# Start-up rework: tensor-engine warm-up matmuls during the first gather, and a later hand-over from the first batch tile to the second

A Trainium2 kernel in raw Bass, reviewed for correctness before it was run.

## The reference

~~~python
import numpy as np
import jax
import jax.numpy as jnp
def _softmax(x, axis=-1):
    return jax.nn.softmax(x, axis=axis)
def _gelu(x):
    return jax.nn.gelu(x, approximate=True)
def _silu(x):
    return jax.nn.silu(x)
def _sigmoid(x):
    return jax.nn.sigmoid(x)
def _layernorm(x, axis=-1, eps=1e-05):
    m = jnp.mean(x, axis=axis, keepdims=True)
    v = jnp.var(x, axis=axis, keepdims=True)
    return (x - m) / jnp.sqrt(v + eps)
def _scatter_add(tgt, idx, src, axis=0):
    return tgt.at[idx].add(src)
def _segment_sum(src, seg, n):
    return jax.ops.segment_sum(src, seg, n)
kernel_name = 'mk_dlrm_tower_d1_rec_r8_d1eba5'
def setup_inputs(seed: int=0):
    np.random.seed(seed)
    _w = jnp.asarray
    def _rec_inputs():
        import jax
        import jax.numpy as jnp
        _tk = jax.random.key(seed)
        dense_ctx = jax.random.normal(jax.random.fold_in(_tk, 190), (1024, 16), jnp.float32)
        ids = jnp.stack([jax.random.randint(jax.random.fold_in(_tk, 200 + f), (1024,), 0, v, jnp.int32) for f, v in enumerate([125000, 125000, 1250, 1250, 1000, 12500, 1000, 1000, 1000, 1250, 12500, 125000, 1250, 12500, 1250, 1000, 1250, 1250, 125000, 125000, 12500, 1000, 1000, 1250, 12500, 12500, 12500, 1250, 1250, 12500, 1250, 125000, 12500, 1250, 1250, 12500, 1000, 1000, 1250])], axis=1)
        tbl_0 = 0.05 * jax.random.normal(jax.random.fold_in(_tk, 500 + 0), (125000, 32), jnp.float32)
        tbl_1 = 0.05 * jax.random.normal(jax.random.fold_in(_tk, 500 + 1), (125000, 32), jnp.float32)
        tbl_2 = 0.05 * jax.random.normal(jax.random.fold_in(_tk, 500 + 2), (1250, 32), jnp.float32)
        tbl_3 = 0.05 * jax.random.normal(jax.random.fold_in(_tk, 500 + 3), (1250, 32), jnp.float32)
        tbl_4 = 0.05 * jax.random.normal(jax.random.fold_in(_tk, 500 + 4), (1000, 32), jnp.float32)
        tbl_5 = 0.05 * jax.random.normal(jax.random.fold_in(_tk, 500 + 5), (12500, 32), jnp.float32)
        tbl_6 = 0.05 * jax.random.normal(jax.random.fold_in(_tk, 500 + 6), (1000, 32), jnp.float32)
        tbl_7 = 0.05 * jax.random.normal(jax.random.fold_in(_tk, 500 + 7), (1000, 32), jnp.float32)
        tbl_8 = 0.05 * jax.random.normal(jax.random.fold_in(_tk, 500 + 8), (1000, 32), jnp.float32)
        tbl_9 = 0.05 * jax.random.normal(jax.random.fold_in(_tk, 500 + 9), (1250, 32), jnp.float32)
        tbl_10 = 0.05 * jax.random.normal(jax.random.fold_in(_tk, 500 + 10), (12500, 32), jnp.float32)
        tbl_11 = 0.05 * jax.random.normal(jax.random.fold_in(_tk, 500 + 11), (125000, 32), jnp.float32)
        tbl_12 = 0.05 * jax.random.normal(jax.random.fold_in(_tk, 500 + 12), (1250, 32), jnp.float32)
        tbl_13 = 0.05 * jax.random.normal(jax.random.fold_in(_tk, 500 + 13), (12500, 32), jnp.float32)
        tbl_14 = 0.05 * jax.random.normal(jax.random.fold_in(_tk, 500 + 14), (1250, 32), jnp.float32)
        tbl_15 = 0.05 * jax.random.normal(jax.random.fold_in(_tk, 500 + 15), (1000, 32), jnp.float32)
        tbl_16 = 0.05 * jax.random.normal(jax.random.fold_in(_tk, 500 + 16), (1250, 32), jnp.float32)
        tbl_17 = 0.05 * jax.random.normal(jax.random.fold_in(_tk, 500 + 17), (1250, 32), jnp.float32)
        tbl_18 = 0.05 * jax.random.normal(jax.random.fold_in(_tk, 500 + 18), (125000, 32), jnp.float32)
        tbl_19 = 0.05 * jax.random.normal(jax.random.fold_in(_tk, 500 + 19), (125000, 32), jnp.float32)
        tbl_20 = 0.05 * jax.random.normal(jax.random.fold_in(_tk, 500 + 20), (12500, 32), jnp.float32)
        tbl_21 = 0.05 * jax.random.normal(jax.random.fold_in(_tk, 500 + 21), (1000, 32), jnp.float32)
        tbl_22 = 0.05 * jax.random.normal(jax.random.fold_in(_tk, 500 + 22), (1000, 32), jnp.float32)
        tbl_23 = 0.05 * jax.random.normal(jax.random.fold_in(_tk, 500 + 23), (1250, 32), jnp.float32)
        tbl_24 = 0.05 * jax.random.normal(jax.random.fold_in(_tk, 500 + 24), (12500, 32), jnp.float32)
        tbl_25 = 0.05 * jax.random.normal(jax.random.fold_in(_tk, 500 + 25), (12500, 32), jnp.float32)
        tbl_26 = 0.05 * jax.random.normal(jax.random.fold_in(_tk, 500 + 26), (12500, 32), jnp.float32)
        tbl_27 = 0.05 * jax.random.normal(jax.random.fold_in(_tk, 500 + 27), (1250, 32), jnp.float32)
        tbl_28 = 0.05 * jax.random.normal(jax.random.fold_in(_tk, 500 + 28), (1250, 32), jnp.float32)
        tbl_29 = 0.05 * jax.random.normal(jax.random.fold_in(_tk, 500 + 29), (12500, 32), jnp.float32)
        tbl_30 = 0.05 * jax.random.normal(jax.random.fold_in(_tk, 500 + 30), (1250, 32), jnp.float32)
        tbl_31 = 0.05 * jax.random.normal(jax.random.fold_in(_tk, 500 + 31), (125000, 32), jnp.float32)
        tbl_32 = 0.05 * jax.random.normal(jax.random.fold_in(_tk, 500 + 32), (12500, 32), jnp.float32)
        tbl_33 = 0.05 * jax.random.normal(jax.random.fold_in(_tk, 500 + 33), (1250, 32), jnp.float32)
        tbl_34 = 0.05 * jax.random.normal(jax.random.fold_in(_tk, 500 + 34), (1250, 32), jnp.float32)
        tbl_35 = 0.05 * jax.random.normal(jax.random.fold_in(_tk, 500 + 35), (12500, 32), jnp.float32)
        tbl_36 = 0.05 * jax.random.normal(jax.random.fold_in(_tk, 500 + 36), (1000, 32), jnp.float32)
        tbl_37 = 0.05 * jax.random.normal(jax.random.fold_in(_tk, 500 + 37), (1000, 32), jnp.float32)
        tbl_38 = 0.05 * jax.random.normal(jax.random.fold_in(_tk, 500 + 38), (1250, 32), jnp.float32)
        _rk = jax.random.fold_in(_tk, 7)
        W_top1 = 0.0693375 * jax.random.normal(jax.random.fold_in(_tk, 801), (208, 512), jnp.float32)
        W_top2 = 0.0441942 * jax.random.normal(jax.random.fold_in(_tk, 802), (512, 256), jnp.float32)
        W_top3 = 0.0625 * jax.random.normal(jax.random.fold_in(_tk, 803), (256, 1), jnp.float32)
        b_top1 = jnp.zeros((512,), jnp.float32)
        b_top2 = jnp.zeros((256,), jnp.float32)
        return (dense_ctx, ids, tbl_0, tbl_1, tbl_2, tbl_3, tbl_4, tbl_5, tbl_6, tbl_7, tbl_8, tbl_9, tbl_10, tbl_11, tbl_12, tbl_13, tbl_14, tbl_15, tbl_16, tbl_17, tbl_18, tbl_19, tbl_20, tbl_21, tbl_22, tbl_23, tbl_24, tbl_25, tbl_26, tbl_27, tbl_28, tbl_29, tbl_30, tbl_31, tbl_32, tbl_33, tbl_34, tbl_35, tbl_36, tbl_37, tbl_38, W_top1, b_top1, W_top2, b_top2, W_top3)
    dense_ctx, ids, tbl_0, tbl_1, tbl_2, tbl_3, tbl_4, tbl_5, tbl_6, tbl_7, tbl_8, tbl_9, tbl_10, tbl_11, tbl_12, tbl_13, tbl_14, tbl_15, tbl_16, tbl_17, tbl_18, tbl_19, tbl_20, tbl_21, tbl_22, tbl_23, tbl_24, tbl_25, tbl_26, tbl_27, tbl_28, tbl_29, tbl_30, tbl_31, tbl_32, tbl_33, tbl_34, tbl_35, tbl_36, tbl_37, tbl_38, W_top1, b_top1, W_top2, b_top2, W_top3 = _rec_inputs()
    def _L0_rec_setup():
        import jax, jax.numpy as jnp
        import numpy as np
        LAYER_SIZES = (128, 128)
        def _cin_layer(h0, h, W):
            F0, Fi = (h0.shape[1], h.shape[1])
            K = W.shape[1]
            Wr = W.reshape(F0, Fi, K)
            return jnp.einsum('bid,bjd,ijk->bkd', h0, h, Wr)
        key = jax.random.key(seed)
        k1, k2, k3 = jax.random.split(key, 3)
        B, F0, D = (256, 39, 32)
        F1 = LAYER_SIZES[0] // 2
        x = jax.random.normal(k1, (B, F0, D), dtype=jnp.float32)
        W1 = jax.random.normal(k2, (F0 * F0, LAYER_SIZES[0]), dtype=jnp.float32) * 0.05
        W2 = jax.random.normal(k3, (F0 * F1, LAYER_SIZES[1]), dtype=jnp.float32) * 0.05
        return {'x': x, 'W1': W1, 'W2': W2}
    _L0_rec_all = _L0_rec_setup()
    _L0_rec_in = {k: v for k, v in _L0_rec_all.items() if k in ('W1', 'W2')}
    del _L0_rec_all
    return {'dense_ctx': dense_ctx, 'ids': ids, 'tbl_0': tbl_0, 'tbl_1': tbl_1, 'tbl_2': tbl_2, 'tbl_3': tbl_3, 'tbl_4': tbl_4, 'tbl_5': tbl_5, 'tbl_6': tbl_6, 'tbl_7': tbl_7, 'tbl_8': tbl_8, 'tbl_9': tbl_9, 'tbl_10': tbl_10, 'tbl_11': tbl_11, 'tbl_12': tbl_12, 'tbl_13': tbl_13, 'tbl_14': tbl_14, 'tbl_15': tbl_15, 'tbl_16': tbl_16, 'tbl_17': tbl_17, 'tbl_18': tbl_18, 'tbl_19': tbl_19, 'tbl_20': tbl_20, 'tbl_21': tbl_21, 'tbl_22': tbl_22, 'tbl_23': tbl_23, 'tbl_24': tbl_24, 'tbl_25': tbl_25, 'tbl_26': tbl_26, 'tbl_27': tbl_27, 'tbl_28': tbl_28, 'tbl_29': tbl_29, 'tbl_30': tbl_30, 'tbl_31': tbl_31, 'tbl_32': tbl_32, 'tbl_33': tbl_33, 'tbl_34': tbl_34, 'tbl_35': tbl_35, 'tbl_36': tbl_36, 'tbl_37': tbl_37, 'tbl_38': tbl_38, 'W_top1': W_top1, 'b_top1': b_top1, 'W_top2': W_top2, 'b_top2': b_top2, 'W_top3': W_top3, 'L0_rec_W1': _L0_rec_in['W1'], 'L0_rec_W2': _L0_rec_in['W2']}
def reference(dense_ctx, ids, tbl_0, tbl_1, tbl_2, tbl_3, tbl_4, tbl_5, tbl_6, tbl_7, tbl_8, tbl_9, tbl_10, tbl_11, tbl_12, tbl_13, tbl_14, tbl_15, tbl_16, tbl_17, tbl_18, tbl_19, tbl_20, tbl_21, tbl_22, tbl_23, tbl_24, tbl_25, tbl_26, tbl_27, tbl_28, tbl_29, tbl_30, tbl_31, tbl_32, tbl_33, tbl_34, tbl_35, tbl_36, tbl_37, tbl_38, W_top1, b_top1, W_top2, b_top2, W_top3, L0_rec_W1, L0_rec_W2):
    import jax
    import jax.numpy as jnp
    def _L0_rec_ref(x, W1, W2):
        import jax, jax.numpy as jnp
        import numpy as np
        LAYER_SIZES = (128, 128)
        def _cin_layer(h0, h, W):
            F0, Fi = (h0.shape[1], h.shape[1])
            K = W.shape[1]
            Wr = W.reshape(F0, Fi, K)
            return jnp.einsum('bid,bjd,ijk->bkd', h0, h, Wr)
        conv1 = _cin_layer(x, x, W1)
        half = LAYER_SIZES[0] // 2
        hidden1 = conv1[:, :half, :]
        final1 = conv1[:, half:, :]
        conv2 = _cin_layer(x, hidden1, W2)
        final = jnp.concatenate([final1, conv2], axis=1)
        return jnp.sum(final, axis=2)
    e = jnp.stack([tbl_0[ids[:, 0]], tbl_1[ids[:, 1]], tbl_2[ids[:, 2]], tbl_3[ids[:, 3]], tbl_4[ids[:, 4]], tbl_5[ids[:, 5]], tbl_6[ids[:, 6]], tbl_7[ids[:, 7]], tbl_8[ids[:, 8]], tbl_9[ids[:, 9]], tbl_10[ids[:, 10]], tbl_11[ids[:, 11]], tbl_12[ids[:, 12]], tbl_13[ids[:, 13]], tbl_14[ids[:, 14]], tbl_15[ids[:, 15]], tbl_16[ids[:, 16]], tbl_17[ids[:, 17]], tbl_18[ids[:, 18]], tbl_19[ids[:, 19]], tbl_20[ids[:, 20]], tbl_21[ids[:, 21]], tbl_22[ids[:, 22]], tbl_23[ids[:, 23]], tbl_24[ids[:, 24]], tbl_25[ids[:, 25]], tbl_26[ids[:, 26]], tbl_27[ids[:, 27]], tbl_28[ids[:, 28]], tbl_29[ids[:, 29]], tbl_30[ids[:, 30]], tbl_31[ids[:, 31]], tbl_32[ids[:, 32]], tbl_33[ids[:, 33]], tbl_34[ids[:, 34]], tbl_35[ids[:, 35]], tbl_36[ids[:, 36]], tbl_37[ids[:, 37]], tbl_38[ids[:, 38]]], axis=1)
    z = _L0_rec_ref(e, L0_rec_W1, L0_rec_W2)
    z = z.reshape(z.shape[0], -1)
    h = jnp.concatenate([z, dense_ctx], axis=1)
    h = jnp.maximum(h @ W_top1 + b_top1, 0.0)
    h = jnp.maximum(h @ W_top2 + b_top2, 0.0)
    y = h @ W_top3
    return y
_drawn_inputs = setup_inputs
def setup_inputs(seed=0):
    import zlib
    import numpy as np
    out = dict(_drawn_inputs(seed))
    spreads = {'b_top1': (0.0, 0.1), 'b_top2': (0.0, 0.1)}
    factors = {'tbl_0': 4.905,
     'tbl_1': 4.732,
     'tbl_2': 4.813,
     'tbl_3': 4.895,
     'tbl_4': 4.904,
     'tbl_5': 4.576,
     'tbl_6': 4.772,
     'tbl_7': 4.643,
     'tbl_8': 4.739,
     'tbl_9': 4.788,
     'tbl_10': 5.009,
     'tbl_11': 4.558,
     'tbl_12': 4.825,
     'tbl_13': 4.652,
     'tbl_14': 4.351,
     'tbl_15': 4.97,
     'tbl_16': 4.579,
     'tbl_17': 4.671,
     'tbl_18': 4.933,
     'tbl_19': 5.077,
     'tbl_20': 4.946,
     'tbl_21': 4.907,
     'tbl_22': 4.789,
     'tbl_23': 5.068,
     'tbl_24': 4.375,
     'tbl_25': 4.741,
     'tbl_26': 4.801,
     'tbl_27': 4.497,
     'tbl_28': 4.911,
     'tbl_29': 4.67,
     'tbl_30': 4.33,
     'tbl_31': 4.583,
     'tbl_32': 4.905,
     'tbl_33': 4.392,
     'tbl_34': 4.878,
     'tbl_35': 4.853,
     'tbl_36': 5.121,
     'tbl_37': 4.575,
     'tbl_38': 4.634,
     'L0_rec_W2': 5.796}
    for name, (base, spread) in spreads.items():
        noise = np.random.default_rng([zlib.crc32(name.encode()), seed]).standard_normal(out[name].shape)
        drawn = base * np.exp(spread * noise) if base else spread * noise
        out[name] = jnp.asarray(drawn.astype(out[name].dtype))
    for name, factor in factors.items():
        out[name] = (out[name] * factor).astype(out[name].dtype)
    return out
~~~

## The kernel before

This version passed the check below.

~~~python
def build(nc, dense_ctx, ids, tables, w1a, w1b, select, ident, w1, w2, wt1, bt1, wt2, bt2, wt3, out):
    from contextlib import ExitStack
    import concourse.bass as bass
    from concourse import mybir
    FP32 = mybir.dt.float32
    BF16 = mybir.dt.bfloat16
    I32 = mybir.dt.int32
    ALU = mybir.AluOpType
    ACT = mybir.ActivationFunctionType
    BATCH, F = ids.shape
    D = tables[0].shape[1]
    NCTX = dense_ctx.shape[1]
    K1 = w1.shape[1]
    HID = K1 // 2
    FIN1 = K1 - HID
    K2 = w2.shape[1]
    M1, M2 = wt2.shape
    ROWS = select.shape[0]
    NP = w1a.shape[1]
    P = 128
    G4 = P // D
    TB = P
    NTB = BATCH // TB
    TILES = TB // G4
    BLK = 8
    QB = TILES // BLK
    HALF = 512
    TH = HALF // P
    NH = BATCH // HALF
    TPH = NTB // NH
    ILO = (F + 1) // 2
    IHI = F - ILO
    THIRD = F // 3
    GPACK = [(0, F, 2 * THIRD), (64, 2 * THIRD, THIRD), (96, THIRD, 0)]
    GROWS = 96 + THIRD
    HXW = HID + F
    FILLS = [(0, 3), (3, 6), (6, 8)]
    NF = len(FILLS)
    NZ = 2 * NP
    BY_B0, BY_B1, SELF, BY_B2 = range(4)
    NG = 4
    Z_OF = [0, 4, 8, 10]
    ROOM = [0, 4, 0, 8]
    ROOM_AFTER = [-1, -2, 1, 0]
    WEIGHTS = [(1, 2), (3, 4), (0,), (5, 6)]
    MC1, MC2 = M1 // P, M2 // P
    NM = 2 + MC1 + MC2 + 1
    Z_FREE, MAIN_FREE, A_FREE, PG_FREE = 4, NG, 2, 2 + 2 * NF
    with ExitStack() as ctx:
        def sb(name, shape, dt=FP32):
            return ctx.enter_context(nc.sbuf_tensor(name, shape, dt))
        def pb(name):
            return ctx.enter_context(nc.psum_tensor(name, [P, 512], FP32))
        def sem(name):
            return ctx.enter_context(nc.semaphore(name))
        ids_sb = sb("ids_sb", [P, NTB, F], I32)
        idx = sb("idx", [P, F], I32)
        ident_f = sb("ident_f", [P, P])
        ident_b = sb("ident_b", [P, P], BF16)
        sel = sb("sel", [ROWS, 5 * ROWS], BF16)
        w1s = sb("w1s", [ROWS, NP, HID])
        w2f = sb("w2f", [P, ILO, K2])
        w1f = sb("w1f", [GROWS, THIRD, FIN1])
        wt1c = sb("wt1c", [K2, M1])
        wt1f = sb("wt1f", [FIN1 + NCTX, M1])
        wt2_sb = sb("wt2_sb", [P, MC1, M2])
        wt3_sb = sb("wt3_sb", [P, MC2])
        bt1_sb = sb("bt1_sb", [P, MC1])
        bt2_sb = sb("bt2_sb", [P, MC2])
        ctx_sb = sb("ctx_sb", [P, NTB, NCTX])
        gath = sb("gath", [P, F, D])
        xT = sb("xT", [P, F, TILES])
        resid = sb("resid", [P, BLK, F])
        parts = sb("parts", [P, 2, BLK, ROWS], BF16)
        xs = sb("xs", [ROWS, 2, 2 * HALF], BF16)
        hx = sb("hx", [P, QB, BLK, HXW])
        xblk = sb("xblk", [P, QB, BLK, G4, F])
        opA = sb("opA", [ROWS, 2, 2, 2, HALF])
        z = sb("z", [ROWS, 3 * 4, HALF])
        h_sb = sb("h_sb", [P, HALF])
        pq = sb("pq", [P, ILO, HALF])
        gq = sb("gq", [GROWS, THIRD, HALF])
        f1_sb = sb("f1_sb", [FIN1 + NCTX, HALF])
        rows_sb = sb("rows_sb", [FIN1 + NCTX, BATCH])
        ctxT = rows_sb[FIN1:, :]
        y_sb = rows_sb[0:1, :]
        w1a_sb = pq[0:ROWS, 8, 0:NP * HID].rearrange("p (n k) -> p n k", n=NP)
        w1b_sb = pq[0:ROWS, 9, 0:NP * HID].rearrange("p (n k) -> p n k", n=NP)
        sel_f = pq[0:ROWS, 10:12, :].rearrange("p a n -> p (a n)")[:, 0:5 * ROWS]
        w1f_swap = pq[0:64 + THIRD, 12:14, :].rearrange("p a n -> p (a n)")[:, 0:THIRD * FIN1].rearrange("p (s k) -> p s k", k=FIN1)
        gath_first = pq[:, 14:17, :].rearrange("p a n -> p (a n)")[:, 0:F * D].rearrange("p (f d) -> p f d", d=D)
        r1 = pq[:, 0:MC1, :]
        r2 = pq[:, MC1:MC1 + MC2, :]
        c2_sb = pq[0:K2, MC1 + MC2, :]
        bank_T = pb("bank_T")
        bank_A = [pb("bank_A0"), pb("bank_A1")]
        bank_B = [pb("bank_B0"), pb("bank_B1")]
        bank_H = pb("bank_H")
        bank_G = [pb("bank_G0"), pb("bank_G1")]
        partsT_ps = bank_T[:, :].bitcast(BF16)
        s_ids = sem("s_ids")
        s_sel = sem("s_sel")
        s_ident = sem("s_ident")
        s_w1 = sem("s_w1")
        s_ctx = sem("s_ctx")
        s_wfin = sem("s_wfin")
        s_w1f = sem("s_w1f")
        s_wmlp = sem("s_wmlp")
        s_gath0 = sem("s_gath0")
        s_gath = sem("s_gath")
        s_out = sem("s_out")
        s_const = sem("s_const")
        s_clear = sem("s_clear")
        s_xT = sem("s_xT")
        s_resid = sem("s_resid")
        s_low = sem("s_low")
        s_z = sem("s_z")
        s_idx = sem("s_idx")
        s_issue = sem("s_issue")
        s_high = sem("s_high")
        s_mid = sem("s_mid")
        s_xcopy = sem("s_xcopy")
        s_xs = sem("s_xs")
        s_opA = sem("s_opA")
        s_h = sem("s_h")
        s_hT = sem("s_hT")
        s_pgc = sem("s_pgc")
        s_ctxT = sem("s_ctxT")
        s_fc = sem("s_fc")
        s_ctxps = sem("s_ctxps")
        s_partsT = sem("s_partsT")
        s_A = sem("s_A")
        s_B = sem("s_B")
        s_main = sem("s_main")
        s_ht = sem("s_ht")
        s_pg = sem("s_pg")
        s_fin = sem("s_fin")
        block = ctx.enter_context(nc.Block())
        @block.sync
        def _(sp):
            sp.dma_start(ids_sb[:, :, :], ids.rearrange("(t p) f -> p t f", p=P)).then_inc(s_ids, 16)
            sp.dma_start(ident_f[:, :], ident).then_inc(s_ident, 16)
            sp.dma_start(sel_f[:, :], select).then_inc(s_sel, 16)
            sp.dma_start(w1a_sb[:, :, :], w1a).then_inc(s_w1, 16)
            sp.dma_start(w1b_sb[:, :, :], w1b).then_inc(s_w1, 16)
            sp.dma_start(ctx_sb[:, :, :], dense_ctx.rearrange("(t p) c -> p t c", p=P)).then_inc(s_ctx, 16)
            w2v = w2.rearrange("(i j) m -> j i m", j=HID)
            sp.wait_ge(s_clear, 1)
            sp.dma_start(w2f[0:HID, :, :], w2v[:, 0:ILO, :]).then_inc(s_wfin, 16)
            sp.dma_start(w2f[HID:P, 0:IHI, :], w2v[:, ILO:F, :]).then_inc(s_wfin, 16)
            w1v = w1.rearrange("(c i) k -> c i k", i=F)
            for p0, n, i0 in GPACK:
                sp.dma_start(w1f[p0:p0 + n, :, :], w1v[0:n, i0:i0 + THIRD, HID:K1]).then_inc(s_w1f, 16)
            w1t = w1.rearrange("(i c) k -> c i k", c=F)
            for p0, n, i0 in GPACK[:2]:
                sp.dma_start(w1f_swap[p0:p0 + i0, :, :], w1t[0:i0, i0:i0 + THIRD, HID:K1]).then_inc(s_w1f, 16)
            sp.dma_start(wt1c[:, :], wt1[FIN1:FIN1 + K2, :]).then_inc(s_wmlp, 16)
            sp.dma_start(wt1f[0:FIN1, :], wt1[0:FIN1, :]).then_inc(s_wmlp, 16)
            sp.dma_start(wt1f[FIN1:, :], wt1[FIN1 + K2:, :]).then_inc(s_wmlp, 16)
            sp.dma_start(wt2_sb[:, :, :], wt2.rearrange("(c p) m -> p c m", p=P)).then_inc(s_wmlp, 16)
            with nc.allow_non_contiguous_dma("three small vectors"):
                sp.dma_start(wt3_sb[:, :], wt3.rearrange("(c p) o -> p (c o)", p=P)).then_inc(s_wmlp, 16)
                sp.dma_start(bt1_sb[:, :], bt1.rearrange("(c p) -> p c", p=P)).then_inc(s_wmlp, 16)
                sp.dma_start(bt2_sb[:, :], bt2.rearrange("(c p) -> p c", p=P)).then_inc(s_wmlp, 16)
            sp.wait_ge(s_fc, NM * (NH + 1))
            sp.dma_start(out.rearrange("b o -> o b"), y_sb[:, :]).then_inc(s_out, 16)
            sp.wait_ge(s_out, 16)
        @block.gpsimd
        def _(pool):
            def gather(dst, indices, signal):
                for f in range(F):
                    pool.indirect_dma_start(
                        out=dst[:, f, :], out_offset=None, in_=tables[f],
                        in_offset=bass.IndirectOffsetOnAxis(ap=indices[:, f:f + 1], axis=0)).then_inc(signal, 16)
            pool.wait_ge(s_ids, 16)
            pool.sem_inc(s_issue, 1)
            gather(gath_first, ids_sb[:, 0, :], s_gath0)
            with pool.Fori(1, NTB) as t:
                with pool.If(t > 1):
                    pool.wait_ge(s_xT, t)
                nc.gpsimd.tensor_copy(idx[:, :], ids_sb[:, bass.ds(t, 1), :].rearrange("p a f -> p (a f)")).then_inc(s_idx, 1)
                pool.wait_ge(s_idx, t)
                pool.sem_inc(s_issue, 1)
                gather(gath, idx, s_gath)
        def x_tiles(q):
            return xT[:, :, q * BLK:(q + 1) * BLK].rearrange("p f t -> p t f")
        def part(q, n):
            return parts[:, q % 2, :, n * F:(n + 1) * F]
        @block.vector
        def _(dve):
            dve.wait_ge(s_ident, 16)
            nc.vector.tensor_copy(ident_b[:, :], ident_f[:, :])
            dve.wait_ge(s_sel, 16)
            nc.vector.tensor_copy(sel[:, :], sel_f[:, :])
            dve.wait_ge(s_w1, 32)
            nc.vector.tensor_tensor(w1s[:, :, :], w1a_sb[:, :, :], w1b_sb[:, :, :], ALU.add).then_inc(s_const, 1)
            nc.vector.memset(xblk[:, :, :, :, :], 0.0)
            nc.vector.memset(gq[:, :, :], 0.0)
            nc.vector.memset(w1f[:, :, :], 0.0)
            nc.vector.memset(w2f[HID:P, IHI:ILO, :], 0.0)
            nc.vector.memset(pq[HID:P, IHI:ILO, :], 0.0).then_inc(s_clear, 1)
            dve.wait_ge(s_w1f, 16 * 5)
            for n, (p0, _, i0) in enumerate(GPACK[:2]):
                nc.vector.tensor_tensor(w1f[p0:p0 + i0, :, :], w1f[p0:p0 + i0, :, :], w1f_swap[p0:p0 + i0, :, :],
                                        ALU.add).then_inc(s_const, 1)
            def transpose_tile(src):
                nc.vector.transpose(xT[:, :, :].rearrange("p f t -> p (f t)"),
                                    src.rearrange("p f d -> p (f d)")).then_inc(s_xT, 1)
            def residual(k, q):
                dve.wait_ge(s_high, k + 1)
                if not (isinstance(k, int) and k == 0):
                    dve.wait_ge(s_low, k)
                nc.vector.tensor_tensor(resid[:, :, :], x_tiles(q), part(q, 0), ALU.subtract).then_inc(s_resid, 1)
            def low_part(k, q):
                dve.wait_ge(s_mid, k + 1)
                nc.vector.tensor_tensor(part(q, 2), resid[:, :, :], part(q, 1), ALU.subtract).then_inc(s_low, 1)
            def products(k, q, group):
                a = opA[:, q % 2, :, :, :]
                dve.wait_ge(s_main, NG * k + ROOM_AFTER[group] + MAIN_FREE)
                for h in range(2):
                    if group == SELF:
                        nc.vector.tensor_tensor(z[:, ROOM[group] + h, :], a[:, 0, h, :], a[:, 1, h, :], ALU.mult).then_inc(s_z, 1)
                        continue
                    v = (BY_B0, BY_B1, BY_B2).index(group)
                    dve.wait_ge(s_B, 6 * k + 2 * v + h + 1)
                    for u in range(2):
                        if v == 0:
                            dve.wait_ge(s_opA, 4 * k + A_FREE + 2 * u + h + 1)
                        nc.vector.tensor_tensor(z[:, ROOM[group] + 2 * h + u, :], a[:, u, h, :],
                                                bank_B[h][0:ROWS, :], ALU.mult).then_inc(s_z, 1)
            dve.wait_ge(s_gath0, 16 * F)
            transpose_tile(gath_first)
            for q in range(2):
                dve.wait_ge(s_xT, 1)
                nc.vector.tensor_copy(part(q, 0), x_tiles(q)).then_inc(s_high, 1)
                residual(q, q)
                dve.wait_ge(s_resid, q + 1)
                nc.vector.tensor_copy(part(q, 1), resid[:, :, :]).then_inc(s_mid, 1)
                low_part(q, q)
            with dve.Fori(0, NTB) as t:
                for q in range(QB):
                    k = t * QB + q
                    q2 = (q + 2) % QB
                    products(k, q, BY_B0)
                    if q == 2:
                        with dve.If(t < NTB - 1):
                            dve.wait_ge(s_xcopy, k + 2)
                            dve.wait_ge(s_gath, (t + 1) * (16 * F))
                            transpose_tile(gath[:, :, :])
                    products(k, q, BY_B1)
                    products(k, q, SELF)
                    if q < 2:
                        residual(k + 2, q2)
                    else:
                        with dve.If(t < NTB - 1):
                            residual(k + 2, q2)
                    products(k, q, BY_B2)
                    if q < 2:
                        low_part(k + 2, q2)
                    else:
                        with dve.If(t < NTB - 1):
                            low_part(k + 2, q2)
        @block.scalar
        def _(act):
            act.sem_inc(s_opA, A_FREE)
            act.sem_inc(s_h, 1)
            act.sem_inc(s_hT, 1)
            act.sem_inc(s_pgc, PG_FREE)
            act.sem_inc(s_fc, NM)
            def copy(dst, src):
                return nc.scalar.activation(dst, src, ACT.Copy)
            def high_part(q):
                copy(part(q, 0), x_tiles(q)).then_inc(s_high, 1)
            def mid_part(k, q):
                act.wait_ge(s_resid, k + 1)
                copy(part(q, 1), resid[:, :, :]).then_inc(s_mid, 1)
            def place_x(q):
                copy(hx[:, q, :, HID:HXW], x_tiles(q))
                for g in range(G4):
                    rows = slice(g * D, (g + 1) * D)
                    last = copy(xblk[rows, q, :, g, :], x_tiles(q)[rows])
                last.then_inc(s_xcopy, 1)
            def copy_parts(k, q):
                act.wait_ge(s_partsT, k + 1)
                copy(xs[:, q % 2, :], partsT_ps[0:ROWS, :]).then_inc(s_xs, 1)
            def copy_A(k, q, u):
                for h in range(2):
                    act.wait_ge(s_A, 4 * k + 2 * u + h + 1)
                    copy(opA[:, q % 2, u, h, :], bank_A[h][0:ROWS, :]).then_inc(s_opA, 1)
            def copy_hidden(k):
                act.wait_ge(s_main, NG * (k + 1) + MAIN_FREE)
                act.wait_ge(s_ht, k + 1)
                copy(h_sb[:, :], bank_H[:, :]).then_inc(s_h, 1)
            def copy_hiddenT(k, q):
                act.wait_ge(s_ht, k + 2)
                copy(hx[:, q, :, 0:HID].rearrange("p (g t) c -> p t g c", g=2),
                     bank_T[:, :].rearrange("p (t g c) -> p t g c", t=TH, g=2)).then_inc(s_hT, 1)
            def copy_pg(k, q, i, j):
                t0, t1 = FILLS[j]
                act.wait_ge(s_pg, NF * (k + 2) + j + 1)
                src = bank_G[(NF * q + j) % 2][:, 0:(t1 - t0) * G4 * F].rearrange("p (t g f) -> p f g t", g=G4, f=F)
                def col(dst):
                    view = dst.rearrange("p f (i g t) -> p f i g t", i=TPH, g=G4)
                    view = view[:, :, bass.ds(i, 1), :, q * BLK + t0:q * BLK + t1]
                    return view.rearrange("p f i g t -> p f (i g) t")
                copy(col(pq[0:HID, :, :]), src[0:HID, 0:ILO])
                copy(col(pq[HID:P, 0:IHI, :]), src[0:HID, ILO:F])
                for p0, n, i0 in GPACK:
                    last = copy(col(gq[p0:p0 + n, :, :]), src[HID:HID + n, i0:i0 + THIRD])
                last.then_inc(s_pgc, 1)
            for n in range(2):
                act.wait_ge(s_ctxps, n + 1)
                copy(ctxT[:, n * 512:(n + 1) * 512], bank_G[n][0:NCTX, :]).then_inc(s_ctxT, 1)
            copy_parts(0, 0)
            copy_A(0, 0, 0)
            copy_A(0, 0, 1)
            act.wait_ge(s_clear, 1)
            place_x(0)
            place_x(1)
            act.wait_ge(s_low, 2)
            with act.Fori(0, NH) as hb:
                with act.Fori(0, TPH) as i:
                    t = hb * TPH + i
                    before = nc.s_assert_within(i - 1, 0, TPH - 1, skip_runtime_bounds_check_because="used where i > 0")
                    for q in range(QB):
                        k = t * QB + q
                        q_1, qn, q2 = (q - 1) % QB, (q + 1) % QB, (q + 2) % QB
                        def finish_before():
                            copy_hidden(k - 1)
                            if q == 0 or q >= 2:
                                copy_pg(k - 2, q2, i if q >= 2 else before, 1)
                            else:
                                with act.If(i > 0):
                                    copy_pg(k - 2, q2, before, 1)
                            copy_hiddenT(k - 1, q_1)
                            if q == 0 or q >= 2:
                                copy_pg(k - 2, q2, i if q >= 2 else before, 2)
                            else:
                                with act.If(i > 0):
                                    copy_pg(k - 2, q2, before, 2)
                        def split_ahead():
                            act.wait_ge(s_partsT, k + 1)
                            high_part(q2)
                        def copy_operands(ahead):
                            copy_A(k + 1, qn, 0)
                            if ahead:
                                mid_part(k + 2, q2)
                            copy_A(k + 1, qn, 1)
                            if ahead:
                                place_x(q2)
                        if q > 0:
                            finish_before()
                        else:
                            with act.If(i > 0):
                                finish_before()
                        if q < 2:
                            split_ahead()
                        else:
                            with act.If(t < NTB - 1):
                                if q == 2:
                                    act.wait_ge(s_xT, t + 2)
                                split_ahead()
                        if q > 0:
                            copy_pg(k - 1, q_1, i, 0)
                        else:
                            with act.If(i > 0):
                                copy_pg(k - 1, q_1, before, 0)
                        if q < 2:
                            copy_parts(k + 1, qn)
                            copy_operands(True)
                        elif q == 2:
                            copy_parts(k + 1, qn)
                            copy_A(k + 1, qn, 0)
                            with act.If(t < NTB - 1):
                                mid_part(k + 2, q2)
                            copy_A(k + 1, qn, 1)
                            with act.If(t < NTB - 1):
                                place_x(q2)
                        else:
                            with act.If(t < NTB - 1):
                                copy_parts(k + 1, qn)
                                copy_operands(True)
                last = (hb + 1) * (TPH * QB) - 1
                copy_hidden(last)
                copy_pg(last - 1, QB - 2, TPH - 1, 1)
                copy_hiddenT(last, QB - 1)
                copy_pg(last - 1, QB - 2, TPH - 1, 2)
                for j in range(NF):
                    copy_pg(last, QB - 1, TPH - 1, j)
                done = hb * NM
                def fin(n):
                    act.wait_ge(s_fin, done + n + 1)
                    return bank_G[n % 2]
                act.wait_ge(s_ctxT, 2)
                copy(f1_sb[FIN1:, :], ctxT[:, bass.ds(hb * HALF, HALF)])
                b1 = fin(0)
                copy(f1_sb[0:FIN1, 0:HALF // 2], b1[0:FIN1, 0:HALF // 2])
                copy(f1_sb[0:FIN1, HALF // 2:HALF], b1[64:64 + FIN1, 0:HALF // 2]).then_inc(s_fc, 1)
                copy(c2_sb[:, :], fin(1)[0:K2, :]).then_inc(s_fc, 1)
                act.wait_ge(s_wmlp, 16 * 7)
                for c in range(MC1):
                    nc.scalar.activation(r1[:, c, :], fin(2 + c)[:, :], ACT.Relu, bias=bt1_sb[:, c:c + 1]).then_inc(s_fc, 1)
                for c in range(MC2):
                    nc.scalar.activation(r2[:, c, :], fin(2 + MC1 + c)[:, :], ACT.Relu, bias=bt2_sb[:, c:c + 1]).then_inc(s_fc, 1)
                copy(y_sb[:, bass.ds(hb * HALF, HALF)], fin(NM - 1)[0:1, :]).then_inc(s_fc, 1)
        @block.tensor
        def _(pe):
            pe.sem_inc(s_main, MAIN_FREE)
            pe.sem_inc(s_ht, 1)
            pe.sem_inc(s_pg, 2 * NF)
            pe.sem_inc(s_z, Z_FREE)
            def matmul(dst, lhsT, rhs, first=True, last=True):
                return nc.tensor.matmul(dst, lhsT, rhs, start=first, stop=last)
            def transpose_parts(k, q):
                pe.wait_ge(s_low, k + 1)
                pe.wait_ge(s_hT, k)
                for t in range(BLK):
                    last = nc.tensor.transpose(partsT_ps[0:ROWS, t * P:(t + 1) * P], parts[:, q % 2, t, :], ident_b[:, :])
                last.then_inc(s_partsT, 1)
            def operand(n, q, h, bank, signal):
                matmul(bank[h][0:ROWS, :], sel[:, n * ROWS:(n + 1) * ROWS],
                       xs[:, q % 2, h * HALF:(h + 1) * HALF]).then_inc(signal, 1)
            def operand_A(k, q, u):
                if u == 0:
                    pe.wait_ge(s_xs, k + 1)
                for h in range(2):
                    pe.wait_ge(s_opA, 4 * k + 2 * u + h + 1)
                    operand(u, q, h, bank_A, s_A)
            def operand_B(k, q, v):
                for h in range(2):
                    pe.wait_ge(s_z, NZ * k + Z_FREE + (-2, 2, 6)[v] + 2 * h)
                    operand(2 + v, q, h, bank_B, s_B)
            def main(k, group):
                if group == BY_B0:
                    pe.wait_ge(s_h, k + 1)
                count = 2 * len(WEIGHTS[group])
                pe.wait_ge(s_z, NZ * k + Z_FREE + Z_OF[group] + count)
                for u, prod in enumerate(WEIGHTS[group]):
                    for h in range(2):
                        slot = ROOM[group] + len(WEIGHTS[group]) * h + u
                        last = matmul(bank_H[64 * h:64 * h + HID, :], w1s[:, prod, :], z[:, slot, :],
                                      first=group == BY_B0 and u == 0, last=group == BY_B2 and u == 1)
                last.then_inc(s_main, 1)
            def transpose_hidden(k):
                pe.wait_ge(s_h, k + 2)
                with_t = k + 1
                pe.wait_ge(s_xs, with_t + 1)
                for t in range(TH):
                    last = nc.tensor.transpose(bank_T[:, t * P:(t + 1) * P], h_sb[:, t * P:(t + 1) * P], ident_f[:, :])
                last.then_inc(s_ht, 1)
            def fill_pg(k, q, j):
                if j == 0:
                    pe.wait_ge(s_hT, k + 2)
                    pe.wait_ge(s_xcopy, k + 1)
                pe.wait_ge(s_pgc, NF * k + j - 1 + PG_FREE)
                for n, t in enumerate(range(*FILLS[j])):
                    last = matmul(bank_G[(NF * q + j) % 2][0:HXW, n * G4 * F:(n + 1) * G4 * F], hx[:, q, t, :],
                                  xblk[:, q, t, :, :].rearrange("p g f -> p (g f)"))
                last.then_inc(s_pg, 1)
            pe.wait_ge(s_ident, 16)
            pe.wait_ge(s_ctx, 16)
            for n in range(2):
                for t in range(NTB // 2):
                    last = nc.tensor.transpose(bank_G[n][0:NCTX, t * P:(t + 1) * P], ctx_sb[:, n * NTB // 2 + t, :], ident_f[:, :])
                last.then_inc(s_ctxps, 1)
            pe.wait_ge(s_const, 3)
            pe.wait_ge(s_ctxT, 2)
            pe.wait_ge(s_low, 1)
            for t in range(BLK):
                last = nc.tensor.transpose(partsT_ps[0:ROWS, t * P:(t + 1) * P], parts[:, 0, t, :], ident_b[:, :])
            last.then_inc(s_partsT, 1)
            operand_A(0, 0, 0)
            operand_A(0, 0, 1)
            operand_B(0, 0, 0)
            with pe.Fori(0, NH) as hb:
                with pe.Fori(0, TPH) as i:
                    t = hb * TPH + i
                    for q in range(QB):
                        k = t * QB + q
                        q_1, qn, q2 = (q - 1) % QB, (q + 1) % QB, (q + 2) % QB
                        def finish_before():
                            operand_B(k, q, 0)
                            main(k - 1, BY_B2)
                            if q == 0 or q >= 2:
                                fill_pg(k - 2, q2, 1)
                                fill_pg(k - 2, q2, 2)
                            else:
                                with pe.If(i > 0):
                                    fill_pg(k - 2, q2, 1)
                                    fill_pg(k - 2, q2, 2)
                            transpose_hidden(k - 1)
                        if q > 0:
                            finish_before()
                        else:
                            with pe.If(i > 0):
                                finish_before()
                        operand_B(k, q, 1)
                        main(k, BY_B0)
                        if q > 0:
                            fill_pg(k - 1, q_1, 0)
                        else:
                            with pe.If(i > 0):
                                fill_pg(k - 1, q_1, 0)
                        if q < QB - 1:
                            transpose_parts(k + 1, qn)
                        else:
                            with pe.If(t < NTB - 1):
                                transpose_parts(k + 1, qn)
                        operand_B(k, q, 2)
                        main(k, BY_B1)
                        if q < QB - 1:
                            operand_A(k + 1, qn, 0)
                            main(k, SELF)
                            operand_A(k + 1, qn, 1)
                        else:
                            with pe.If(t < NTB - 1):
                                operand_A(k + 1, qn, 0)
                            main(k, SELF)
                            with pe.If(t < NTB - 1):
                                operand_A(k + 1, qn, 1)
                last_k = (hb + 1) * (TPH * QB) - 1
                with pe.If(hb < NH - 1):
                    operand_B(last_k + 1, 0, 0)
                main(last_k, BY_B2)
                fill_pg(last_k - 1, QB - 2, 1)
                fill_pg(last_k - 1, QB - 2, 2)
                pe.wait_ge(s_h, last_k + 2)
                with pe.If(hb < NH - 1):
                    pe.wait_ge(s_xs, last_k + 2)
                for t in range(TH):
                    last = nc.tensor.transpose(bank_T[:, t * P:(t + 1) * P], h_sb[:, t * P:(t + 1) * P], ident_f[:, :])
                last.then_inc(s_ht, 1)
                for j in range(NF):
                    fill_pg(last_k, QB - 1, j)
                done = hb * NM
                pe.wait_ge(s_wfin, 16 * 2)
                pe.wait_ge(s_wmlp, 16 * 7)
                pe.wait_ge(s_pgc, NF * (last_k + 1) + PG_FREE)
                for f in range(THIRD):
                    for h in range(2):
                        last = matmul(bank_G[0][64 * h:64 * h + FIN1, 0:HALF // 2], w1f[:, f, :],
                                      gq[:, f, h * HALF // 2:(h + 1) * HALF // 2], f == 0, f == THIRD - 1)
                last.then_inc(s_fin, 1)
                for f in range(ILO):
                    last = matmul(bank_G[1][:, :], w2f[:, f, :], pq[:, f, :], f == 0, f == ILO - 1)
                last.then_inc(s_fin, 1)
                def copied(n):
                    pe.wait_ge(s_fc, done + NM + n)
                for c in range(MC1):
                    cols = slice(c * P, (c + 1) * P)
                    copied(1 + c)
                    matmul(bank_G[c % 2][:, :], wt1f[:, cols], f1_sb[:, :], True, False)
                    if c == 0:
                        copied(2)
                    matmul(bank_G[c % 2][:, :], wt1c[:, cols], c2_sb[:, :], False, True).then_inc(s_fin, 1)
                for c in range(MC2):
                    n = 2 + MC1 + c
                    for kc in range(MC1):
                        if c == 0:
                            copied(max(3 + kc, n - 1))
                        elif kc == 0:
                            copied(n - 1)
                        last = matmul(bank_G[n % 2][:, :], wt2_sb[:, kc, c * P:(c + 1) * P], r1[:, kc, :], kc == 0, kc == MC1 - 1)
                    last.then_inc(s_fin, 1)
                for kc in range(MC2):
                    copied(max(3 + MC1 + kc, NM - 2))
                    last = matmul(bank_G[(NM - 1) % 2][0:1, :], wt3_sb[:, kc:kc + 1], r2[:, kc, :], kc == 0, kc == MC2 - 1)
                last.then_inc(s_fin, 1)
                pe.wait_ge(s_fc, done + NM + NM)
ROTATIONS = [(0, 0, 0), (19, 9, 29), (17, 0, 21), (4, 14, 28), (7, 3, 16)]
PRODUCTS = [(0, 1), (0, 2), (1, 2), (0, 3), (1, 3), (0, 4), (1, 4)]
def pair_rows(fields):
    seen, direct, swapped = set(), [], []
    for a, b in PRODUCTS:
        for ra, rb in zip(ROTATIONS[a], ROTATIONS[b]):
            distance = min((ra - rb) % fields, (rb - ra) % fields)
            new = distance not in seen
            seen.add(distance)
            for i in range(fields):
                p, q = (i + ra) % fields, (i + rb) % fields
                direct.append(p * fields + q if new else -1)
                swapped.append(q * fields + p if new and distance else -1)
    assert len(seen) == fields // 2 + 1
    return direct, swapped
def kernel(**inputs):
    import numpy as np
    import concourse.bacc as bacc
    from concourse import mybir
    from concourse.bass_utils import run_bass_kernel_spmd
    batch, fields = inputs["ids"].shape
    hidden = inputs["L0_rec_W1"].shape[1] // 2
    rows = 3 * fields
    w1 = np.asarray(inputs["L0_rec_W1"])
    padded = np.concatenate([w1[:, :hidden], np.zeros((1, hidden), w1.dtype)])
    w1a, w1b = (np.ascontiguousarray(padded[np.array(r)].reshape(len(PRODUCTS), rows, hidden).transpose(1, 0, 2))
                for r in pair_rows(fields))
    select = np.zeros((3, fields, 5, 3, fields), np.float32)
    for n, rots in enumerate(ROTATIONS):
        for r, off in enumerate(rots):
            for i in range(fields):
                select[:, (i + off) % fields, n, r, i] = 1.0
    arrays = {"dense_ctx": inputs["dense_ctx"], "ids": inputs["ids"]}
    arrays.update({f"tbl_{f}": inputs[f"tbl_{f}"] for f in range(fields)})
    arrays.update({"w1a": w1a, "w1b": w1b, "select": select.reshape(rows, 5 * rows), "ident": np.eye(128, dtype=np.float32),
                   "w1": w1, "w2": inputs["L0_rec_W2"], "wt1": inputs["W_top1"], "bt1": inputs["b_top1"],
                   "wt2": inputs["W_top2"], "bt2": inputs["b_top2"], "wt3": inputs["W_top3"]})
    nc = bacc.Bacc("TRN2", target_bir_lowering=False, num_devices=1)
    feeds, aps = {}, {}
    for name, a in arrays.items():
        a = np.ascontiguousarray(a)
        feeds[f"in_{name}"] = a
        aps[name] = nc.dram_tensor(f"in_{name}", a.shape, mybir.dt.from_np(a.dtype), kind="ExternalInput").ap()
    out = nc.dram_tensor("out_y", (batch, 1), mybir.dt.float32, kind="ExternalOutput").ap()
    build(nc, aps["dense_ctx"], aps["ids"], [aps[f"tbl_{f}"] for f in range(fields)], aps["w1a"], aps["w1b"],
          aps["select"], aps["ident"], aps["w1"], aps["w2"], aps["wt1"], aps["bt1"], aps["wt2"], aps["bt2"], aps["wt3"], out)
    result = run_bass_kernel_spmd(nc, [feeds], core_ids=[0])
    return result.results[0]["out_y"]
~~~

## The change

The tensor engine idles while the first embedding gather lands, so its clock is cold when the main loop starts. The change paces a few dummy matmuls against the last eight gathers, so that the array is already busy when the first real transpose arrives. In the first batch tile it also moves the wait for the second tile's gather behind products and copies that do not need it, so Vector and Scalar do not stall early on data still in flight. Later tiles keep their former order.

~~~diff
--- before.py
+++ after.py
@@ -44,8 +44,9 @@
     ROOM_AFTER = [-1, -2, 1, 0]
     WEIGHTS = [(1, 2), (3, 4), (0,), (5, 6)]
     MC1, MC2 = M1 // P, M2 // P
     NM = 2 + MC1 + MC2 + 1
+    WARM = 8
     Z_FREE, MAIN_FREE, A_FREE, PG_FREE = 4, NG, 2, 2 + 2 * NF
     with ExitStack() as ctx:
         def sb(name, shape, dt=FP32):
             return ctx.enter_context(nc.sbuf_tensor(name, shape, dt))
@@ -236,29 +237,41 @@
                 residual(q, q)
                 dve.wait_ge(s_resid, q + 1)
                 nc.vector.tensor_copy(part(q, 1), resid[:, :, :]).then_inc(s_mid, 1)
                 low_part(q, q)
+            def next_tile(t):
+                dve.wait_ge(s_xcopy, t * QB + 4)
+                dve.wait_ge(s_gath, (t + 1) * (16 * F))
+                transpose_tile(gath[:, :, :])
             with dve.Fori(0, NTB) as t:
                 for q in range(QB):
                     k = t * QB + q
                     q2 = (q + 2) % QB
                     products(k, q, BY_B0)
                     if q == 2:
-                        with dve.If(t < NTB - 1):
-                            dve.wait_ge(s_xcopy, k + 2)
-                            dve.wait_ge(s_gath, (t + 1) * (16 * F))
-                            transpose_tile(gath[:, :, :])
+                        with dve.If(t > 0):
+                            with dve.If(t < NTB - 1):
+                                next_tile(t)
                     products(k, q, BY_B1)
                     products(k, q, SELF)
                     if q < 2:
                         residual(k + 2, q2)
+                    elif q == 2:
+                        with dve.If(t > 0):
+                            with dve.If(t < NTB - 1):
+                                residual(k + 2, q2)
+                        with dve.If(t == 0):
+                            next_tile(t)
                     else:
                         with dve.If(t < NTB - 1):
                             residual(k + 2, q2)
                     products(k, q, BY_B2)
                     if q < 2:
                         low_part(k + 2, q2)
                     else:
+                        if q == 2:
+                            with dve.If(t == 0):
+                                residual(k + 2, q2)
                         with dve.If(t < NTB - 1):
                             low_part(k + 2, q2)
         @block.scalar
         def _(act):
@@ -354,12 +367,15 @@
                             with act.If(i > 0):
                                 finish_before()
                         if q < 2:
                             split_ahead()
+                        elif q == 2:
+                            with act.If(t > 0):
+                                with act.If(t < NTB - 1):
+                                    act.wait_ge(s_xT, t + 2)
+                                    split_ahead()
                         else:
                             with act.If(t < NTB - 1):
-                                if q == 2:
-                                    act.wait_ge(s_xT, t + 2)
                                 split_ahead()
                         if q > 0:
                             copy_pg(k - 1, q_1, i, 0)
                         else:
@@ -370,11 +386,16 @@
                             copy_operands(True)
                         elif q == 2:
                             copy_parts(k + 1, qn)
                             copy_A(k + 1, qn, 0)
-                            with act.If(t < NTB - 1):
+                            with act.If(t > 0):
+                                with act.If(t < NTB - 1):
+                                    mid_part(k + 2, q2)
+                            copy_A(k + 1, qn, 1)
+                            with act.If(t == 0):
+                                act.wait_ge(s_xT, 2)
+                                split_ahead()
                                 mid_part(k + 2, q2)
-                            copy_A(k + 1, qn, 1)
                             with act.If(t < NTB - 1):
                                 place_x(q2)
                         else:
                             with act.If(t < NTB - 1):
@@ -464,8 +485,12 @@
                     last = nc.tensor.transpose(bank_G[n][0:NCTX, t * P:(t + 1) * P], ctx_sb[:, n * NTB // 2 + t, :], ident_f[:, :])
                 last.then_inc(s_ctxps, 1)
             pe.wait_ge(s_const, 3)
             pe.wait_ge(s_ctxT, 2)
+            for f in range(F - WARM, F):
+                pe.wait_ge(s_gath0, 16 * (f + 1))
+                for _ in range(8 if f == F - WARM else 4):
+                    matmul(bank_H[0:ROWS, :], sel[:, 0:ROWS], sel[:, 0:512])
             pe.wait_ge(s_low, 1)
             for t in range(BLK):
                 last = nc.tensor.transpose(partsT_ps[0:ROWS, t * P:(t + 1) * P], parts[:, 0, t, :], ident_b[:, :])
             last.then_inc(s_partsT, 1)
~~~

## The check

The check is the build for the chip, then a run in the instruction-level simulator with its race detector on. The run must end, and the outputs must be finite and agree with the reference within bounds. The ways it can end:

A. it passes
B. a data race: two accesses to the same memory (SBUF, PSUM or DRAM) that nothing orders, a PSUM bank conflict among them
C. a semaphore race: a wait that different increments can meet, or an increment or clear that is not ordered with a wait and can change what the wait sees
D. deadlock or hang: instructions wait on each other for ever, whether the build finds the cycle, the simulator stops, or the run times out
E. NaN or inf turns up in an output or on the way
F. wrong values: finite, but they differ from the reference by more than the check allows
G. a read of memory that was never written or still holds another tile's data, or an access out of bounds
H. the build refuses the kernel: no space, an operand or instruction that the hardware rules do not allow, or a check of the builder such as low-precision accumulation
I. the chip stops the program with an error

## The review, before the run

**Warm-up waits.** This is the riskiest place. Pool issues 39 indirect DMAs back to back, each with `.then_inc(signal, 16)` on `s_gath0`, and nothing on Pool waits between them. Before the change the only wait on `s_gath0` was Vector's `dve.wait_ge(s_gath0, 16 * F)`, which is 624. That is the full total, so only one set of increments can meet it.

The new line `pe.wait_ge(s_gath0, 16 * (f + 1))` runs for f = 31..38, with thresholds 512, 528, ..., 624. The first seven are partial. All 39 gathers may be in flight, so any mix of increments summing to 512 releases the first wait.

The Trainium skill's "DMA: Bandwidth & Descriptors" page says that DMA completion is not FIFO per issuing engine, and that a partial count over several in-flight DMAs on one semaphore identifies none of them. The dummy matmuls read only `sel`, so no data depends on which gathers landed. The wait itself is still ambiguous, and a detector that checks semaphores would object to that.

The rest of the kernel avoids this pattern. `s_w1` (32), `s_w1f` (80), `s_wfin` (32) and `s_wmlp` (112) are all waited at their totals. `s_gath0` is kept apart from `s_gath`, whose next round is issued only after `s_xT` confirms the previous round was consumed.

**Warm-up operands.** `sel` is [117, 585] bf16, so `sel[:, 0:512]` is in range. The output `bank_H[0:ROWS, :]` is 117 × 512 fp32, one bank. `pe.wait_ge(s_const, 3)` covers Vector's earlier write of `sel`. Only the tensor engine uses `bank_H` at that point. The first real `main` starts fresh groups on rows 0–63 and 64–127, so the dummy results are overwritten. Safe.

**Vector, t = 0, q = 2.** The order is now B0, B1, SELF, `next_tile(0)`, B2, `residual(4, 0)`, `low_part(4, 0)`. `next_tile` waits `s_xcopy >= 4`: two start-up `place_x` calls plus those of q = 0 and q = 1. Scalar's reads of the old `xT` are therefore finished before the transpose. `residual` needs `s_high >= 5` and `s_low >= 4`, and the latter protects `resid`. Its read of the new `xT` is ordered through Scalar's `s_xT` wait and `s_high`. Safe.

**Scalar, t = 0, q = 2.** `copy_A(3, 3, 1)` needs `operand_A(3, 3, 1)`, which follows `main(2, SELF)`. Vector issues the SELF products before `next_tile`, so there is no cycle there. Scalar then waits `s_xT >= 2` and `s_partsT >= 3`, raises `s_high` to 5, and waits `s_resid >= 5` in `mid_part`. Vector reaches `residual(4)` after B2. B2 needs `s_B` from `operand_B(2, 2, 2)` and `s_main >= 12`, neither of which waits for this Scalar block. Then `s_mid` = 5 and `s_low` = 5, which releases `transpose_parts(4)` at q = 3. No deadlock found.

**Buffer reuse.** `parts[:, 0]` is rewritten only after `s_partsT >= 3`, the transposes of k = 2. `place_x(0)` still follows the copies of the k = 0 pair fills, so `hx` and `xblk` are free. Pool's refill of `gath` still waits for `s_xT`.

**Other trips.** For t = 1..6 the nested Ifs keep the former order, and `t * QB + 4` equals the former `k + 2`. For t = 7 nothing is prepared. Each of `s_high`, `s_resid`, `s_mid`, `s_low` and `s_xT` still advances once per former step.

**Build.** `If(t == 0)` is a comparison form not used before, and the nested Ifs add control flow. Both look ordinary, with a small residual risk. Numerics are unchanged.

The place that deserves the least trust is the partial-count wait on `s_gath0`.

A 0.29, B 0.03, C 0.58, D 0.03, E 0.01, F 0.01, G 0.01, H 0.03, I 0.01

Forecast: C

## The result

The version failed with a semaphore race.

~~~text
SemaphoreRace: PE (I-1531) waits for semaphore $108 s_gath0 >= 512, which can be met by Pool (I-82) (incremented it to 16), Pool (I-85) (incremented it to 32), Pool (I-88) (incremented it to 48), Pool (I-91) (incremented it to 64), Pool (I-94) (incremented it to 80), Pool (I-97) (incremented it to 96), Pool (I-100) (incremented it to 112), Pool (I-103) (incremented it to 128), Pool (I-106) (incremented it to 144), Pool (I-109) (incremented it to 160), Pool (I-112) (incremented it to 176), Pool (I-115) (incremented it to 192), Pool (I-118) (incremented it to 208), Pool (I-121) (incremented it to 224), Pool (I-124) (incremented it to 240), Pool (I-127) (incremented it to 256), Pool (I-130) (incremented it to 272), Pool (I-133) (incremented it to 288), Pool (I-136) (incremented it to 304), Pool (I-139) (incremented it to 320), Pool (I-142) (incremented it to 336), Pool (I-145) (incremented it to 352), Pool (I-148) (incremented it to 368), Pool (I-151) (incremented it to 384), Pool (I-154) (incremented it to 400), Pool (I-157) (incremented it to 416), Pool (I-160) (incremented it to 432), Pool (I-163) (incremented it to 448), Pool (I-166) (incremented it to 464), Pool (I-169) (incremented it to 480), Pool (I-172) (incremented it to 496), Pool (I-175) (incremented it to 512) and also  [cut]
~~~

## The repair

A later version passed the same check. Against the failing version:

~~~diff
--- before.py
+++ after.py
@@ -170,6 +170,8 @@
         def _(pool):
             def gather(dst, indices, signal):
                 for f in range(F):
+                    if signal is s_gath0 and f >= F - WARM:
+                        pool.sem_inc(s_issue, 1)
                     pool.indirect_dma_start(
                         out=dst[:, f, :], out_offset=None, in_=tables[f],
                         in_offset=bass.IndirectOffsetOnAxis(ap=indices[:, f:f + 1], axis=0)).then_inc(signal, 16)
@@ -487,7 +489,7 @@
             pe.wait_ge(s_const, 3)
             pe.wait_ge(s_ctxT, 2)
             for f in range(F - WARM, F):
-                pe.wait_ge(s_gath0, 16 * (f + 1))
+                pe.wait_ge(s_issue, 2 + f - (F - WARM))
                 for _ in range(8 if f == F - WARM else 4):
                     matmul(bank_H[0:ROWS, :], sel[:, 0:ROWS], sel[:, 0:512])
             pe.wait_ge(s_low, 1)
~~~

## Which parts matter

Each of these was run through the same check:

- only the part of the repair at lines 173 to 173 (from `pool.indirect_dma_start(`) of the failing version: failed with a semaphore race, as before
- only the part of the repair at lines 490 to 490 (from `pe.wait_ge(s_gath0, 16 * (f + 1))`) of the failing version: deadlocked ("DeadlockException: Deadlock detected! / simulate(): machine quiescent with 52 timeline(s) still parked — deadlock: /   core 0 I-1540: parked on DeviceAcquire { device: Engine { engine: PE, component: WAIT_STAGE }, role: OTHER, parts: DeviceParts { mask: 65535, mode: 0 } }")

## Why

**The fault.** The fault is the line `pe.wait_ge(s_gath0, 16 * (f + 1))` in the warm-up loop `for f in range(F - WARM, F)`. With F = 39 and WARM = 8 the loop runs f = 31..38, so its thresholds are 512, 528, ..., 624.

Pool raises `s_gath0` in the first call of `gather`. That call issues 39 indirect DMAs, each ending in `.then_inc(signal, 16)`, with no wait between them. The total is 39 × 16 = 624.

A wait at 512 needs 32 gathers' worth of increments out of 39 that may all be in flight. No line fixes which ones arrive first. The Trainium skill's page "DMA: Bandwidth & Descriptors" states that completion does not follow issue order, and that a partial count over several in-flight DMAs identifies none of them.

**The message.** The tool stops at the wait `>= 512`, which is the first trip, f = 31. It lists Pool instructions I-82 to I-175 in steps of three. That is 32 increments, recorded at 16 up to 512, followed by "and also". The text is cut there, so the remaining candidates are not printed.

Vector's wait on the same semaphore, `dve.wait_ge(s_gath0, 16 * F)`, asks for the whole 624. It needs every increment, so it has only one meaning, and the version before passed with it. The next six warm-up thresholds are partial too, so they should have the same defect. The run stopped before showing that.

**The repair.** PE now waits `pe.wait_ge(s_issue, 2 + f - (F - WARM))`, which is 2..9. Pool executes `pool.sem_inc(s_issue, 1)` before each of the last eight first-round gathers.

Pool has already raised `s_issue` to 1 before `gather(gath_first, ...)`, so the new increments make it 2..9. They are steps of one from one engine's instruction stream, outside any DMA completion, so each threshold belongs to one particular increment. The later increments in Pool's loop come after 9. Nothing in the failing version waited on `s_issue`.

Both parts are needed, as the runs of the parts show:

- With only the Pool part, PE still waits on `s_gath0`, and the semaphore race remains.
- With only the PE part, the run deadlocks. The printed message shows PE parked but names no semaphore; what follows comes from the code.

**The deadlock of the PE part alone.** In PE's stream the warm-up waits stand before `operand_B(0, 0, 0)`. Without the new Pool line, `s_issue` is 1 before the first gather and 2 in Pool's trip t = 1.

The increment to 3 is in trip t = 2, behind `pool.wait_ge(s_xT, t)`, which asks for 2. The second `s_xT` increment is Vector's `next_tile(0)` at q = 2. In Vector's stream that stands after `products(0, 0, BY_B0)`, which waits `s_B >= 1`. PE raises `s_B` in `operand_B(0, 0, 0)`, after the warm-up.

So PE waits for `s_issue >= 3`, Pool for Vector, and Vector for PE.

**Cure or silence.** The ambiguous wait is gone, so this cures the race. It also changes the meaning of the pacing: the dummy matmuls now follow the issue of gathers and no longer their landing. The landing of the data is still guarded by Vector's wait at 624.

The reordering in Vector and Scalar (`next_tile`, the `t == 0` branches) is untouched by the repair and stands in the version that passed, so it has no part in the fault. The evidence does not settle whether the warm-up makes the kernel faster in either form.

## On a chip

Probably only the checker objects here: the dummy matmuls read only `sel`, `s_gath0` does reach 624, and Vector waits for that full count before it uses `gath_first`, so an early release changes only the warm-up's timing. By the Trainium skill's "DMA: Bandwidth & Descriptors" page a partial wait like these could let a reader see stale data if it guarded gathered rows, since a partial count does not say which transfers have landed. This rests on that page and the code; no chip run is shown.

## The review in hindsight

The review was right. The deciding step was to set the thresholds 512 to 624 against the 39 increments of 16 and to note that "nothing on Pool waits between them", so "any mix of increments summing to 512 releases the first wait". It then separated harm to data from ambiguity of the wait. It saw that the matmuls read only `sel`, and still held that "a detector that checks semaphores would object".

The comparison with `s_w1`, `s_w1f`, `s_wfin` and `s_wmlp`, all waited at their totals, confirmed that the new wait broke the kernel's own pattern. The later passing version keeps the Vector and Scalar reordering, which agrees with the review's finding no deadlock or hazard there. No real flaw in its reasoning shows.

## What to carry to other kernels

When several DMAs raise one semaphore with no wait between them, wait only for the full total; a partial threshold can be met by different increments, and the check rejected it here although no data depended on it. For pacing alone, count issue steps with increments placed in one engine's instruction stream. Before moving a wait to another semaphore, list every increment of that semaphore and what stands in front of each, since a threshold whose increment lies behind the waiter deadlocks.
